# A change to a kernel

A Trainium2 kernel in Tile. Each change is traced through the code before it is run; then its result is given, and at the end why.

## The inputs

From the reference program:

~~~python
kernel_name = 'mk_gnn_ffn_d2_gnn_r16_41ebc5'
~~~

The reference program's inputs, by name, type and shape:

~~~text
x: float32 [6250, 256]
src: int32 [100000]
dst: int32 [100000]
edge_weight: float32 [100000]
L0_gnn_weight_l: float32 [256, 256]
L0_gnn_bias_l: float32 [256]
L0_gnn_weight_r: float32 [256, 256]
L0_gnn_bias_r: float32 [256]
L0_ffn_Wr: float32 [256, 8]
L0_ffn_br: float32 [8]
L0_ffn_W1: float32 [8, 256, 256]
L0_ffn_b1: float32 [8, 256]
L0_ffn_g1: float32 [8, 256]
L0_ffn_be1: float32 [8, 256]
L0_ffn_m1: float32 [8, 256]
L0_ffn_v1: float32 [8, 256]
L0_ffn_W2: float32 [8, 256, 256]
L0_ffn_b2: float32 [8, 256]
L0_ffn_g2: float32 [8, 256]
L0_ffn_be2: float32 [8, 256]
L0_ffn_m2: float32 [8, 256]
L0_ffn_v2: float32 [8, 256]
L0_ffn_Wo: float32 [8, 256, 256]
L0_ffn_bo: float32 [8, 256]
L1_gnn_weight: float32 [256, 256]
L1_gnn_bias: float32 [256]
L1_ffn_router_w: float32 [32, 256]
L1_ffn_router_b: float32 [32]
L1_ffn_W1: float32 [32, 256, 64]
L1_ffn_b1: float32 [32, 64]
L1_ffn_W2: float32 [32, 64, 256]
L1_ffn_b2: float32 [32, 256]
~~~

## The kernel

This version passes the check below. Parts that the changes do not touch are left out, as marked.

~~~python
from contextlib import ExitStack
import concourse.bass as bass
import concourse.tile as tile
from concourse import mybir
from concourse.masks import make_identity
from concourse._compat import with_exitstack
F32 = mybir.dt.float32
F32R = mybir.dt.float32r
BF = mybir.dt.bfloat16
I32 = mybir.dt.int32
AF = mybir.ActivationFunctionType
OP = mybir.AluOpType
AX = mybir.AxisListType
P = 128
N = 6250
D = 256
E = 100000
NT = 49
NLAST = N - (NT - 1) * P
NB = 4
EW = 18
CS = 8
NCOL = 2 * NT * CS
NREAL = -(-E // P)
EC = 800
RW = 18
ROWS = 5760
GC = 32
NG = EC // GC
NPAY = 5
NX0 = 8
NX1 = 32
H1 = 64
NC1 = NX1 * H1 // P
DST_PAD = 8192
SJ = 3
LAG = 10
EARLY = 2
FAR = -2.0 ** 127
SRC_PAD = 8191
NEAR = 576
LN_EPS = 1e-5
BN_EPS = 1e-3
@with_exitstack
def gnn_ffn_kernel(ctx: ExitStack, tc: tile.TileContext, a, out):
    nc = tc.nc
    const = ctx.enter_context(tc.tile_pool(name="const", bufs=1))
    dram = ctx.enter_context(tc.tile_pool(name="dram", bufs=1, space=bass.MemoryType.DRAM))
    work = ctx.enter_context(tc.tile_pool(name="work", bufs=2))
    X = const.tile([P, NT, D], F32, name="X")
    h0 = dram.tile([NT * P, D], F32, name="h0")
    h1 = dram.tile([NT * P, D], F32, name="h1")
    def across(name, pool=const):
        row = a[name]
        t = pool.tile([P, row.shape[0]], F32, name=name + "_b")
        nc.scalar.dma_start(t, bass.AP(tensor=row.tensor, offset=row.offset, ap=[[0, P], [1, row.shape[0]]]))
        return t
    ident = const.tile([P, P], F32, name="ident")
    make_identity(nc, ident)
    col = const.tile([P, P], F32, name="col")
    nc.gpsimd.iota(col, pattern=[[1, P]], base=0, channel_multiplier=0, allow_small_or_imprecise_dtypes=True)
    part = const.tile([P, 1], F32, name="part")
    nc.gpsimd.iota(part, pattern=[[0, 1]], base=0, channel_multiplier=1, allow_small_or_imprecise_dtypes=True)
    src_c = const.tile([P, NCOL], I32, name="src_c")
    val_c = const.tile([P, NCOL], F32, name="val_c")
    dl_c = const.tile([P, NCOL], F32, name="dl_c")
    bads = [const.tile([P, 1], F32, name=f"bad{i}") for i in range(2)]
    badis = [const.tile([P, 1], I32, name=f"badi{i}") for i in range(2)]
    good = const.tile([P, 1], F32, name="good")
    good1 = const.tile([P, 1], F32, name="good1")
    off = const.tile([P, 1], F32, name="off")
    which_x = const.tile([P, NX1], F32, name="which_x")
    nc.gpsimd.iota(which_x, pattern=[[1, NX1]], base=0, channel_multiplier=-1, allow_small_or_imprecise_dtypes=True)
    order = const.tile([P, NX1], F32, name="order")
    nc.gpsimd.iota(order, pattern=[[-1, NX1]], base=NX1, channel_multiplier=0, allow_small_or_imprecise_dtypes=True)
    edges_rec, edges_val = a["edges_rec"], a["edges_val"]
    sorted_ctx = ExitStack()
    kept = sorted_ctx.enter_context(tc.tile_pool(name="kept", bufs=1, side="right"))
    Z = kept.tile([P, 2, NT, NG], F32, name="Z")
    ZJ = kept.tile([P, NT, NG + 1], BF, name="ZJ")
    place = kept.tile([P, EW, NG + 1], BF, name="place")
    nc.gpsimd.iota(place, pattern=[[1, EW], [0, NG + 1]], base=0, channel_multiplier=0,
                   allow_small_or_imprecise_dtypes=True)
    sort_ctx = ExitStack()
    early = sort_ctx.enter_context(tc.tile_pool(name="early", bufs=1))
    psum = sort_ctx.enter_context(tc.tile_pool(name="psum0", bufs=1, space=bass.MemoryType.PSUM))
    pieces = early.tile([P, NPAY - 1, EC], BF, name="pieces")
    last = early.tile([P, EC], F32, name="last")
    tq = early.tile([P, NG, 4, 2, 4], BF, name="tq")
    tb = early.tile([P, EC], BF, name="tb")
    from_p = early.tile([P, NG], F32, name="from_p")
    prep_ctx = ExitStack()
    prep = prep_ctx.enter_context(tc.tile_pool(name="prep", bufs=1))
    srci = prep.tile([P, EC], I32, tag="src", name="srci")
    nc.sync.dma_start(srci, a["e_src"])
    dsti = prep.tile([P, EC], I32, name="dsti")
    nc.sync.dma_start(dsti, a["e_dst"])
    fromi = prep.tile([P, NG], I32, name="fromi")
    e_dst = a["e_dst"]
    nc.scalar.dma_start(fromi, bass.AP(tensor=e_dst.tensor, offset=e_dst.offset, ap=[[0, P], [GC, NG]]))
    vals = prep.tile([P, EC], F32, tag="val", name="vals")
    nc.sync.dma_start(vals, a["e_val"])
# ... lines 103 to 105 left out
    nc.sync.dma_start(X[:NLAST, NT - 1, :], a["x"][(NT - 1) * P:, :])
    nc.sync.dma_start(src_c, a["c_src"])
    nc.sync.dma_start(val_c, a["c_val"])
    def bits(out, of, op, by, scale=1.0):
        t = prep.tile([P, EC], I32, tag="bits", name="bits", bufs=1)
        nc.vector.tensor_scalar(t, of, by, None, op0=op)
        nc.scalar.activation(out, t, AF.Copy, scale=scale)
# ... lines 113 to 116 left out
    nc.vector.tensor_scalar(fromi, fromi, -1.0, None, op0=OP.add)
    nc.vector.tensor_scalar(from_p, fromi, float(P), None, op0=OP.mult)
    nc.vector.tensor_tensor(dsti.rearrange("p (g c) -> p g c", c=GC), dsti.rearrange("p (g c) -> p g c", c=GC),
                            fromi[:, :, None].to_broadcast([P, NG, GC]), OP.subtract)
    nc.vector.tensor_scalar(srci, srci, P - 1, None, op0=OP.bitwise_and)
    nc.vector.scalar_tensor_tensor(dsti, dsti, float(P), srci, op0=OP.mult, op1=OP.add)
    bits(pieces[:, 0, :], dsti, OP.arith_shift_right, 8, 256.0)
    bits(pieces[:, 1, :], dsti, OP.bitwise_and, 255)
# ... lines 125 to 128 left out
    wlr = early.tile([P, 2, 2, D], F32, name="wlr")
# ... lines 130 to 132 left out
    bias0r = across("L0_gnn_bias_r", early)
    nc.gpsimd.tensor_add(bias0, bias0, bias0r)
    bias1 = across("L1_gnn_bias")
    br0 = across("L0_ffn_br")
    br1 = across("L1_ffn_router_b")
    wg1 = const.tile([P, 2, D], F32, name="wg1")
    nc.scalar.dma_start(wg1, a["L1_gnn_weight"].rearrange("(k p) d -> p k d", p=P))
    def gather(pool, h, idx, ahead):
        g = pool.tile([P, D], F32, tag="g", name="g", bufs=ahead)
        nc.gpsimd.indirect_dma_start(out=g, out_offset=None, in_=h,
                                     in_offset=bass.IndirectOffsetOnAxis(ap=idx, axis=0))
        return g
    def by_weight(psum, sums, sT, t, slot=("tr", 1)):
        tr = psum.tile([P, 2, P], F32, tag=slot[0], name="tr", bufs=slot[1])
        for k in range(2):
            nc.tensor.transpose(tr[:, k, :], sums[:, k * P:(k + 1) * P], ident)
        nc.scalar.activation(sT, tr, AF.Copy)
        yield
        ph = psum.tile([P, D], F32, tag="mm", name="ph", bufs=3)
        for k in range(2):
            nc.tensor.matmul(ph, sT[:, k, :], wg1[:, k, :], start=(k == 0), stop=(k == 1))
        nc.vector.tensor_add(X[:, t, :], X[:, t, :], ph)
        yield
    def one_hots(pool, dl, j, hots):
        s = pool.tile([P, SJ, P], F32R, tag="s", name="s", bufs=hots)
        n = min(SJ, dl.shape[1] - j)
        nc.vector.tensor_tensor(s[:, :n], col[:, None, :].to_broadcast([P, n, P]),
                                dl[:, j:j + n, None].to_broadcast([P, n, P]), OP.is_equal)
        return s
    def weighted(pool, h, idx, w, ahead, parts):
        g = gather(pool, h, idx, ahead)
        m = pool.tile([P, 2, D], F32R, tag="m", name="m", bufs=parts)
        nc.scalar.activation(m[:, 0, :], g, AF.Copy, scale=w)
        nc.vector.scalar_tensor_tensor(m[:, 1, :], g, w, m[:, 0, :], op0=OP.mult, op1=OP.subtract)
        return m
    halves = {}
    def columns1(pool, psum, js, h, idx, w, bufs):
        hots, ahead, parts, few = bufs
        first = js.start == 0
        ends = []
        def summed(q, acc):
            yield
            if first and (q % 2 or q == 2 * NB):
                s = first_sums[:, q // 2, :]
            else:
                s = pool.tile([P, D], F32, tag="sums", name="sums", bufs=few)
            nc.scalar.activation(s, acc[:, 0, :], AF.Copy)
            nc.vector.tensor_add(s, s, acc[:, 1, :])
            halves[q] = s
            low, high = slice(0, P // 2), slice(P // 2, P)
            if q % 2:
                nc.vector.tensor_add(s[low], s[low], halves[q - 1][low])
            elif first:
                if 0 < q < 2 * NB:
                    nc.vector.tensor_add(halves[q - 1][high], halves[q - 1][high], s[high])
            else:
                if q == 2 * NB:
                    nc.vector.tensor_add(s, s, first_sums[:, NB, :])
                nc.vector.tensor_add(halves[q - 1][high], halves[q - 1][high], s[high])
                sT = pool.tile([P, 2, P], F32, tag="sT", name="sT", bufs=2)
                yield
                yield from by_weight(psum, halves[q - 1], sT, q // 2 - 1)
        for j in range(js.start, js.stop + (0 if first else LAG)):
            if j < js.stop:
                q, i = divmod(j + CS // 2, CS)
                opens = i == 0 or j == js.start
                done = i == CS - 1 or j == js.stop - 1
                if opens:
                    acc = psum.tile([P, 2, D], F32, tag="agg", name="acc", bufs=2)
                if (j - js.start) % SJ == 0:
                    s = one_hots(pool, dl_c, j, hots)
                m = weighted(pool, h, idx[:, j:j + 1], w[:, j:j + 1], ahead, parts)
                nc.tensor.matmul(acc, s[:, (j - js.start) % SJ, :], m, start=opens, stop=done)
                if done:
                    ends.append((j, summed(q, acc)))
            for at, steps in ends:
                if j - at in (0, 2, LAG - 4, LAG - 1):
                    next(steps, None)
            yield
        for _, steps in ends:
            for _ in steps:
                pass
        yield
    def aggregate_any(psum, h, by_dst, after=None):
        of, by = (slice(0, RW), slice(RW, 2 * RW)) if by_dst else (slice(RW, 2 * RW), slice(0, RW))
        flag = nc.values_load(badis[int(by_dst)][0:1, 0:1], min_val=0, max_val=1)
        with tc.tile_pool(name="any", bufs=1) as pool:
            with tc.If(flag > 0):
                with tc.For_i(0, ROWS, P) as r:
                    rec = pool.tile([P, 2 * RW], I32, tag="rec", name="rec", bufs=1)
                    nc.sync.dma_start(rec, edges_rec[bass.ds(r, P), :])
                    val = pool.tile([P, RW], F32, tag="val", name="val", bufs=1)
                    nc.sync.dma_start(val, edges_val[bass.ds(r, P), :])
                    at = pool.tile([P, RW], I32, tag="at", name="at", bufs=1)
                    nc.vector.tensor_scalar(at, rec[:, of], float(N - 1), None, op0=OP.min)
                    gs = [gather(pool, h, at[:, j:j + 1], RW) for j in range(RW)]
                    for t in range(NT):
                        dl = pool.tile([P, RW], F32, tag="dl", name="dl", bufs=2)
                        nc.vector.tensor_scalar(dl, rec[:, by], float(-P * t), None, op0=OP.add)
                        acc = psum.tile([P, D], F32, tag="agg", name="acc", bufs=2)
                        for j in range(RW):
                            s = pool.tile([P, P], F32, tag="s", name="s", bufs=4)
# ... lines 235 to 240 left out
                        sums = pool.tile([P, D], F32, tag="sums", name="sums", bufs=2)
                        nc.vector.tensor_copy(sums, acc)
                        sT = pool.tile([P, 2, P], F32, tag="sT", name="sT", bufs=2)
# ... lines 244 to 247 left out
    def stats(tiles):
        n = len(tiles)
        mv = work.tile([P, NB, 2], F32, tag="mv", name="mv")
        for j, t in enumerate(tiles):
            st = work.tile([P, 6], F32, tag="st", name="st", bufs=4)
            nc.vector.bn_stats(st, X[:, t, :])
            nc.vector.bn_aggr(mv[:, j, :], st)
        rstd = work.tile([P, NB], F32, tag="rstd", name="rstd")
        nc.vector.tensor_scalar(rstd[:, :n], mv[:, :n, 1], LN_EPS, None, op0=OP.add)
        nc.scalar.activation(rstd[:, :n], rstd[:, :n], AF.Sqrt)
        nc.vector.reciprocal(rstd[:, :n], rstd[:, :n])
        return mv, rstd
    def transposed(psum, xn, to):
        tr = psum.tile([P, 2, P], F32, tag="tr", name="tr", bufs=1)
        for k in range(2):
            nc.tensor.transpose(tr[:, k, :], xn[:, k * P:(k + 1) * P], ident)
        nc.scalar.activation(to, tr, AF.Copy)
    def norm(psum, t, mean, rstd, to):
        xn = work.tile([P, D], F32, tag="xn", name="xn")
        nc.vector.tensor_scalar(xn, X[:, t, :], mean, rstd, op0=OP.subtract, op1=OP.mult)
        transposed(psum, xn, to)
    def norm_t(pool, psum, tiles):
        mv, rstd = stats(tiles)
        nT = pool.tile([P, 2, NB * P], F32, tag="nT", name="nT", bufs=2)
        for j, t in enumerate(tiles):
            norm(psum, t, mv[:, j, 0:1], rstd[:, j:j + 1], nT[:, :, j * P:(j + 1) * P])
        return nT
# ... lines 275 to 279 left out
        def __init__(self, gen):
            self.gen, self.at = gen, 0
        def upto(self, n):
            while self.at < round(n, 3) - 0.99:
                next(self.gen)
                self.at += 1
    def aheads(cum, parts, rests):
        cum = cum + [cum[-1]] * 2
        out, at = [], cum[0]
        for b, rest in enumerate(rests):
            head = parts - rest
            plan = [at + (cum[b + 1] - at) * (u + 1) / head for u in range(head)]
            plan += [cum[b + 1] + (cum[b + 2] - cum[b + 1]) * (u + 1) / parts for u in range(rest)]
            at = plan[-1]
            out.append(plan)
        return out
    CB = GC // 4
    ones = early.tile([P, P], BF, name="ones")
    nc.vector.memset(ones, 1.0)
    row = early.tile([P, P], BF, name="row")
    nc.vector.memset(row, 0.0)
    nc.vector.memset(row[0:1, :], 1.0)
    def check_edges():
        dst_ci = prep.tile([P, NCOL], I32, tag="src", name="dst_ci")
        nc.sync.dma_start(dst_ci, a["c_dst"])
        lows = prep.tile([P, 4], F32, name="lows")
        highs = prep.tile([P, 2], F32, name="highs")
        wrong = prep.tile([P, 2], BF, name="wrong")
        nc.vector.tensor_reduce(lows[:, 0:1], dsti, AX.X, OP.min)
        nc.vector.tensor_reduce(highs[:, 0:1], dsti, AX.X, OP.max)
        border = prep.tile([P, NCOL + CS], F32, tag="bits", name="border")
        nc.gpsimd.iota(border, pattern=[[P // 2, 2 * NT + 1], [0, CS]], base=0, channel_multiplier=0,
                       allow_small_or_imprecise_dtypes=True)
        off_c = prep.tile([P, NCOL], F32, tag="val", name="off_c")
# ... lines 314 to 323 left out
        wrongs = psum.tile([P, 2], F32, tag="tr", name="wrongs", bufs=1)
# ... lines 325 to 327 left out
    tri = early.tile([P, P], BF, name="tri")
    nc.vector.tensor_scalar(tri, col, part, None, op0=OP.is_gt)
    rest_tri = early.tile([P, P], BF, name="rest_tri")
    nc.vector.tensor_scalar(rest_tri, col, part, None, op0=OP.is_le)
    which_t = early.tile([P, NT, 4], BF, name="which_t")
    nc.gpsimd.iota(which_t, pattern=[[1, NT], [0, 4]], base=0, channel_multiplier=0,
                   allow_small_or_imprecise_dtypes=True)
    which_q = early.tile([P, P, 4], BF, name="which_q")
    nc.gpsimd.iota(which_q, pattern=[[1, P], [0, 4]], base=0, channel_multiplier=0,
                   allow_small_or_imprecise_dtypes=True)
    ahead = early.tile([P, 8, 8], BF, name="ahead")
    nc.gpsimd.iota(ahead, pattern=[[1, 8], [-1, 8]], base=0, channel_multiplier=0,
                   allow_small_or_imprecise_dtypes=True)
    nc.vector.tensor_scalar(ahead, ahead, 0.0, None, op0=OP.is_gt)
    base_of = [early.tile([P, NT], BF, tag="base_of", name="base_of", bufs=3)]
    nc.gpsimd.memset(base_of[0], 0.0)
    full_of = [early.tile([P, NT], F32, tag="full_of", name="full_of", bufs=2)]
    nc.gpsimd.memset(full_of[0], 0.0)
    sizes = early.tile([P, NT, NG], F32, name="sizes")
    nc.gpsimd.memset(ZJ[:, :, NG], 0.0)
    def count_group(g):
        cs = slice(g * GC, (g + 1) * GC)
        tg = tb[:, cs].rearrange("p (b c) -> p b c", c=4)
        hot = early.tile([P, CB, NT, 4], BF, tag="hot", name="hot", bufs=3)
        nc.vector.tensor_tensor(hot, tg[:, :, None, :].to_broadcast([P, CB, NT, 4]),
                                which_t[:, None, :, :].to_broadcast([P, CB, NT, 4]), OP.is_equal)
        four = early.tile([P, 4, NT, 4], BF, tag="four", name="four", bufs=1)
        nc.vector.tensor_tensor(four, hot[:, :4], hot[:, 4:], OP.add)
        mine = early.tile([P, 4, NT, 2], BF, tag="mine", name="mine", bufs=2)
        nc.vector.tensor_tensor(mine, four[:, :, :, :2], four[:, :, :, 2:], OP.add)
        count = psum.tile([P, 4, NT], F32, tag="count", name="count", bufs=1)
        base = base_of.pop()
# ... lines 360 to 366 left out
        start = early.tile([P, 4, NT, 4], BF, tag="start", name="start", bufs=2)
# ... lines 368 to 370 left out
        total = early.tile([P, NT], F32, tag="total", name="total", bufs=3)
        nc.scalar.activation(total, count[:, 3, :], AF.Copy)
        return hot, start, base, total
    def settle_group(g, base, total):
        full = full_of.pop()
        nc.vector.scalar_tensor_tensor(ZJ[:, :, g], base, part, full, op0=OP.is_gt, op1=OP.add)
        wrap = early.tile([P, NT], F32, tag="wrap", name="wrap", bufs=2)
        nc.vector.tensor_scalar(wrap, total, float(P), float(-P), op0=OP.is_ge, op1=OP.mult)
        base_of.append(early.tile([P, NT], BF, tag="base_of", name="base_of", bufs=3))
        nc.vector.tensor_tensor(base_of[0], total, wrap, OP.add)
        full_of.append(early.tile([P, NT], F32, tag="full_of", name="full_of", bufs=2))
        nc.vector.scalar_tensor_tensor(full_of[0], total, float(P), full, op0=OP.is_ge, op1=OP.add)
        nc.gpsimd.tensor_sub(sizes[:, :, g], total, base)
    def place_group(g, hot, start):
        cs = slice(g * GC, (g + 1) * GC)
        same = early.tile([P, 4, 8, 8], BF, tag="same", name="same", bufs=1)
# ... lines 387 to 390 left out
        loads = early.tile([P, NPAY, CB, NT, 4], BF, tag="loads", name="loads", bufs=2)
# ... lines 392 to 394 left out
        own = early.tile([P, 2, 4, 4], BF, tag="own", name="own", bufs=2)
        picked = early.tile([P, CB, NT, 4], BF, tag="picked", name="picked", bufs=1)
# ... lines 397 to 402 left out
        pos = early.tile([P, CB, 4], F32, tag="pos", name="pos", bufs=2)
# ... lines 404 to 408 left out
        over = early.tile([P, CB, 4], F32, tag="over", name="over", bufs=2)
        nc.vector.tensor_scalar(over, pos, float(P), float(-P), op0=OP.is_ge, op1=OP.mult)
        place_b = early.tile([P, CB, 4], BF, tag="place_b", name="place_b", bufs=2)
        nc.vector.tensor_tensor(place_b, pos, over, OP.add)
        to = early.tile([P, CB, P, 4], BF, tag="to", name="to", bufs=2)
# ... lines 414 to 418 left out
        put = psum.tile([P, NPAY, NT], F32, tag="put", name="put", bufs=2)
# ... lines 420 to 422 left out
        there = early.tile([P, NPAY, NT], F32, tag="there", name="there", bufs=2)
        nc.scalar.activation(there, put, AF.Copy)
        some = early.tile([P, 2, NT], F32, tag="some", name="some", bufs=2)
# ... lines 426 to 430 left out
    def center0(tiles):
        n = len(tiles)
        mv = work.tile([P, NB, 2], F32, tag="mv", name="mv")
        for j, t in enumerate(tiles):
            st = work.tile([P, 6], F32, tag="st", name="st", bufs=4)
            nc.vector.bn_stats(st, X[:, t, :])
            nc.vector.bn_aggr(mv[:, j, :], st)
        std = work.tile([P, NB], F32, tag="std", name="std", bufs=3)
        nc.vector.tensor_scalar(std[:, :n], mv[:, :n, 1], LN_EPS, None, op0=OP.add)
        shift = work.tile([P, NB], F32, tag="shift", name="shift")
        nc.vector.tensor_scalar(shift[:, :n], mv[:, :n, 0], -1.0, None, op0=OP.mult)
        nc.scalar.activation(std[:, :n], std[:, :n], AF.Sqrt)
        xn = early.tile([P, 2, D], F32, tag="xn0", name="xn0", bufs=2)
# ... lines 444 to 446 left out
    def products0(tiles, xn, std):
        n = len(tiles)
        rstd = work.tile([P, NB], F32, tag="rstd0", name="rstd0")
        nc.vector.reciprocal(rstd[:, :n], std[:, :n])
        hs = early.tile([P, 2, 2, D], F32, tag="hs", name="hs", bufs=2)
        for j, t in enumerate(tiles):
            nT = early.tile([P, 2, P], F32, tag="nT", name="nT", bufs=2)
            transposed(psum, xn[:, j, :], nT)
            ph = psum.tile([P, 2, D], F32, tag="mm", name="ph", bufs=2)
# ... lines 456 to 477 left out
    most = early.tile([P, 2], F32, name="most")
    nc.vector.tensor_reduce(most[:, 0:1], sizes.rearrange("p t g -> p (t g)"), AX.X, OP.max)
    tot = early.tile([P, NT], F32, name="tot")
    nc.vector.scalar_tensor_tensor(tot, full_of[0], float(P), base_of[0], op0=OP.mult, op1=OP.add)
    nc.vector.tensor_reduce(most[:, 1:2], tot, AX.X, OP.max)
    nc.vector.tensor_scalar(most[:, 0:1], most[:, 0:1], float(P), None, op0=OP.is_gt)
    nc.vector.tensor_scalar(most[:, 1:2], most[:, 1:2], float(P * EW), None, op0=OP.is_gt)
    nc.vector.tensor_max(bads[0], bads[0], most[:, 0:1])
    nc.vector.tensor_max(bads[0], bads[0], most[:, 1:2])
    nc.vector.tensor_copy(badis[0], bads[0])
    nc.vector.tensor_scalar(good, bads[0], 1.0, None, op0=OP.is_lt)
    nc.vector.tensor_max(bads[1], bads[1], bads[0])
    nc.vector.tensor_copy(badis[1], bads[1])
    nc.vector.tensor_scalar(good1, bads[1], 1.0, None, op0=OP.is_lt)
    nc.vector.tensor_scalar(off, bads[1], float(DST_PAD), None, op0=OP.mult)
    nc.vector.tensor_scalar(dl_c, dl_c, off, None, op0=OP.add)
    sort_ctx.close()
    with tc.tile_pool(name="psum_any", bufs=1, space=bass.MemoryType.PSUM) as psum:
        aggregate_any(psum, h0, False)
    dense_ctx = ExitStack()
    wts = dense_ctx.enter_context(tc.tile_pool(name="weights", bufs=1))
    psum = dense_ctx.enter_context(tc.tile_pool(name="psum1", bufs=1, space=bass.MemoryType.PSUM))
    w1 = wts.tile([P, NX0, 2, D], F32, name="w1")
    w2 = wts.tile([P, NX0, 2, D], F32, name="w2")
    w1f = w1.rearrange("p e k h -> p (e k h)").rearrange("p (k h) -> p k h", k=2)
    w2f = w2.rearrange("p e k h -> p (e k) h")
    rw = wts.tile([P, 2, NX1], F32, name="rw")
    b1 = wts.tile([P, NC1], F32, name="b1")
    b2 = wts.tile([P, D], BF, name="b2")
    first_sums = wts.tile([P, NB + 1, D], F32, name="first_sums")
    late = blocks0[-1]
    LIM = late[0] * P
    NE = EARLY * GC
    with tc.tile_pool(name="layer0", bufs=1) as wp, tc.tile_pool(name="outs0", bufs=1, side="right") as wo_pool, \
            tc.tile_pool(name="psum_y0", bufs=1, space=bass.MemoryType.PSUM) as psum_y:
        wr = wp.tile([P, 2, NX0], F32, name="wr")
        nc.scalar.dma_start(wr, a["L0_ffn_Wr"].rearrange("(k p) e -> p k e", p=P))
        bo = wp.tile([P, D], F32, name="bo")
        nc.vector.memset(bo, 0.0)
        nc.scalar.dma_start(bo[:NX0, :], a["L0_ffn_bo"])
        gT = wp.tile([P, NB * P], F32, name="gT")
        nc.vector.memset(gT, 0.0)
        bn = wp.tile([P, 2, 5, 2 * NX0], F32, name="bn")
        nc.scalar.dma_start(bn, a["bn"])
        wo = wo_pool.tile([P, NX0, 2, D], F32, name="wo")
        for w, name in ((w1, "L0_ffn_W1"), (w2, "L0_ffn_W2"), (wo, "L0_ffn_Wo")):
            nc.scalar.dma_start(w.rearrange("p e k h -> p (e k) h"), a[name].rearrange("e (k p) h -> p (e k) h", p=P))
        scale = wp.tile([P, 2, 2 * NX0], F32, name="scale")
        shift = wp.tile([P, 2, 2 * NX0], F32, name="shift")
# ... lines 527 to 533 left out
        def edges0(tiles):
            n = len(tiles)
            both = wp.tile([P, NB, EW], F32, tag="of_z", name="both", bufs=6)
            w = wp.tile([P, NB, EW], F32, tag="of_z", name="w", bufs=6)
            for i in range(0, n, 2):
                u = min(2, n - i)
                ts = slice(tiles[i], tiles[i] + u)
                at = wp.tile([P, 2, EW, NG + 1], BF, tag="at", name="at", bufs=1)
                nc.vector.tensor_tensor(at[:, :u], ZJ[:, ts, None, :].to_broadcast([P, u, EW, NG + 1]),
                                        place[:, None].to_broadcast([P, u, EW, NG + 1]), OP.is_equal)
                for z, o in ((Z[:, 0], both), (Z[:, 1], w)):
                    there = wp.tile([P, 2, EW, NG], F32, tag="there", name="there", bufs=1)
                    nc.vector.tensor_tensor(there[:, :u], at[:, :u, :, :NG],
                                            z[:, ts, None, :].to_broadcast([P, u, EW, NG]), OP.mult)
                    nc.vector.tensor_reduce(o[:, i:i + u], there[:, :u], AX.X, OP.add)
            nc.vector.tensor_scalar(w[:, :n], w[:, :n], good, None, op0=OP.mult)
            bothi = wp.tile([P, NB, EW], I32, tag="bothi", name="bothi")
            nc.vector.tensor_copy(bothi[:, :n], both[:, :n])
            idx = wp.tile([P, NB, EW], I32, tag="idx", name="idx", bufs=3)
            nc.vector.tensor_scalar(idx[:, :n], bothi[:, :n], 7, None, op0=OP.arith_shift_right)
            nc.vector.tensor_scalar(idx[:, :n], idx[:, :n], float(N - 1), 0.0, op0=OP.min, op1=OP.max)
            nc.vector.tensor_scalar(bothi[:, :n], bothi[:, :n], P - 1, None, op0=OP.bitwise_and)
            dl = wp.tile([P, NB, EW], F32, tag="dl", name="dl", bufs=3)
            nc.vector.tensor_copy(dl[:, :n], bothi[:, :n])
            return idx, dl, w
        nblk = len(blocks0)
        edges = [edges0(blocks0[0]), edges0(blocks0[1])]
        def aggregate0():
            for b, tiles in enumerate(blocks0):
                idx, dl, w = edges[b]
                for i, t in enumerate(tiles):
                    acc = psum.tile([P, 2, D], F32, tag="agg", name="acc", bufs=2)
                    for j in range(EW):
                        if j % SJ == 0:
                            s = one_hots(wp, dl[:, i, :], j, 3)
                        m = weighted(wp, h0, idx[:, i, j:j + 1], w[:, i, j:j + 1], 12, 6)
                        nc.tensor.matmul(acc, s[:, j % SJ, :], m, start=(j == 0), stop=(j == EW - 1))
                        if j == EW - 1:
                            for half in range(2):
                                nc.vector.tensor_add(X[:, t, :], X[:, t, :], acc[:, half, :])
                        yield
            for _ in columns1(wp, psum, range(NE), h1[:LIM, :], idx_e, w_e, (3, 12, 6, 2)):
                yield
            while True:
                yield
        def begin0(tiles):
            n = len(tiles)
            nw = n * P
            nT = norm_t(wp, psum, tiles)
            pl = psum.tile([P, NB, NX0], F32, tag="tr", name="pl", bufs=1)
            for j in range(n):
                for k in range(2):
                    nc.tensor.matmul(pl[:, j, :], nT[:, k, j * P:(j + 1) * P], wr[:, k, :],
                                     start=(k == 0), stop=(k == 1))
            gate = work.tile([P, NB, NX0], F32, tag="gate", name="gate")
            top = work.tile([P, NB], F32, tag="top", name="top")
            g, m = gate[:, :n, :], top[:, :n]
            nc.vector.tensor_tensor(g, pl[:, :n, :], br0[:, None, :].to_broadcast([P, n, NX0]), OP.add)
            nc.vector.tensor_reduce(m, g, AX.X, OP.max)
            nc.vector.tensor_tensor(g, g, m[:, :, None].to_broadcast([P, n, NX0]), OP.subtract)
            nc.scalar.activation(g, g, AF.Exp)
            nc.vector.tensor_reduce(m, g, AX.X, OP.add)
            nc.vector.reciprocal(m, m)
            nc.vector.tensor_tensor(g, g, m[:, :, None].to_broadcast([P, n, NX0]), OP.mult)
            pg = psum.tile([NX0, NB * P], F32, tag="tr", name="pg", bufs=1)
            for j in range(n):
                nc.tensor.transpose(pg[:, j * P:(j + 1) * P], gate[:, j, :], ident)
            nc.scalar.activation(gT[:NX0, :nw], pg[:, :nw], AF.Copy)
            for j, t in enumerate(tiles):
                py = psum_y.tile([P, D], F32, tag="y", name="py", bufs=2)
                nc.tensor.matmul(py, gT[:, j * P:(j + 1) * P], bo, start=True, stop=True)
                nc.vector.tensor_add(X[:, t, :], X[:, t, :], py)
            return tiles, nT, gate
        def hidden0(layer, block, e, src):
            nw = len(block[0]) * P
            hT = wp.tile([P, 2, NB * P], F32, tag=f"hT{layer}", name="hT", bufs=2)
            for m in range(2):
                ph = psum.tile([P, NB * P], F32, tag="mm", name="ph", bufs=3)
                for k in range(2):
                    nc.tensor.matmul(ph[:, :nw], (w1, w2)[layer][:, e, k, m * P:(m + 1) * P], src[:, k, :nw],
                                     start=(k == 0), stop=(k == 1))
                c = 2 * e + m
                nc.scalar.activation(hT[:, m, :nw], ph[:, :nw], AF.Relu,
                                     bias=shift[:, layer, c:c + 1], scale=scale[:, layer, c:c + 1])
            return hT
        def outs0(block, e, hT):
            tiles, _, gate = block
            for j, t in enumerate(tiles):
                py = psum_y.tile([P, D], F32, tag="y", name="py", bufs=2)
                for k in range(2):
                    nc.tensor.matmul(py, hT[:, k, j * P:(j + 1) * P], wo[:, e, k, :],
                                     start=(k == 0), stop=(k == 1))
                nc.vector.scalar_tensor_tensor(X[:, t, :], py, gate[:, j, e:e + 1], X[:, t, :],
                                               op0=OP.mult, op1=OP.add)
        def end0(tiles):
            n = len(tiles)
            mv, rstd = stats(tiles)
            hs = wp.tile([P, NB, D], F32, tag="hs", name="hs", bufs=1)
            for j, t in enumerate(tiles):
                nc.vector.tensor_scalar(hs[:, j, :], X[:, t, :], mv[:, j, 0:1], rstd[:, j:j + 1],
                                        op0=OP.subtract, op1=OP.mult)
            nc.sync.dma_start(h1[tiles[0] * P:(tiles[0] + n) * P, :].rearrange("(t p) d -> p t d", p=P),
                              hs[:, :n, :])
            for t in tiles:
                nc.vector.tensor_add(X[:, t, :], X[:, t, :], bias1)
            return hs
        def small1():
            nc.sync.dma_start(rw, a["router_t"].rearrange("(k p) e -> p k e", p=P))
            nc.sync.dma_start(b1, a["b1_t"])
            b2f = wp.tile([P, D], F32, tag="hs", name="b2f", bufs=1)
            nc.vector.memset(b2[3 * NX1:, :], 0.0)
            for i in range(3):
                nc.sync.dma_start(b2f[i * NX1:(i + 1) * NX1, :], a["L1_ffn_b2"])
            for i in range(3):
                own = slice(i * NX1, (i + 1) * NX1)
                for _ in range(i):
                    nc.vector.tensor_copy(b2[own, :], b2f[own, :])
                    nc.vector.tensor_sub(b2f[own, :], b2f[own, :], b2[own, :])
                nc.vector.tensor_copy(b2[own, :], b2f[own, :])
        def load1(k, half):
            if k == 0:
                x = a["L1_ffn_W1"][:, half * P:(half + 1) * P, :].rearrange("e p h -> p e h")
                nc.sync.dma_start(w1f[:, half, :].rearrange("p (e h) -> p e h", h=H1), x)
            else:
                cs = slice(half * NC1 // 2, (half + 1) * NC1 // 2)
                x = a["L1_ffn_W2"].rearrange("e h d -> (e h) d").rearrange("(c p) d -> p c d", p=P)
                nc.sync.dma_start(w2f[:, cs, :], x[:, cs, :])
        idx_e = wp.tile([P, NE], I32, name="idx_e")
        w_e = wp.tile([P, NE], F32, name="w_e")
        def early_columns():
            nc.vector.tensor_scalar(w_e, src_c[:, :NE], float(LIM), None, op0=OP.is_lt)
            nc.vector.tensor_tensor(w_e, w_e, val_c[:, :NE], OP.mult)
            nc.vector.tensor_scalar(idx_e, src_c[:, :NE], float(LIM - 1), None, op0=OP.min)
        n_late = len(late)
        wo_f = wo.rearrange("p e k h -> p (e k h)")
        mats = [wo_f[:, i * NEAR:(i + 1) * NEAR] for i in range(n_late)]
        near = wo_f[:, n_late * NEAR:(n_late + 1) * NEAR]
        def missing():
            nc.gpsimd.iota(near, pattern=[[1, NEAR]], base=0, channel_multiplier=0,
                           allow_small_or_imprecise_dtypes=True)
            ts = slice(late[0], late[0] + n_late)
            shape = [P, n_late, EARLY, EARLY]
            at = wp.tile(shape, F32, name="at_m")
            nc.vector.tensor_tensor(at, ZJ[:, ts, None, :EARLY].to_broadcast(shape),
                                    place[:, None, :EARLY, :EARLY].to_broadcast(shape), OP.is_equal)
            both = wp.tile([P, n_late, EARLY], F32, name="both_m")
            w = wp.tile([P, n_late, EARLY], F32, name="w_m")
            for z, o in ((Z[:, 0], both), (Z[:, 1], w)):
                there = wp.tile(shape, F32, tag="there_m", name="there_m", bufs=1)
                nc.vector.tensor_tensor(there, at, z[:, ts, None, :EARLY].to_broadcast(shape), OP.mult)
                nc.vector.tensor_reduce(o, there, AX.X, OP.add)
            nc.vector.tensor_scalar(w, w, good1, None, op0=OP.mult)
            w_r = wp.tile([P, n_late, EARLY], F32R, name="w_r")
            nc.vector.tensor_copy(w_r, w)
            rest = wp.tile([P, n_late, EARLY], F32, name="rest_m")
            nc.vector.tensor_tensor(rest, w, w_r, OP.subtract)
            high = wp.tile([P, n_late, EARLY], F32, name="high_m")
            nc.vector.tensor_copy(high, w_r)
            bothi = wp.tile([P, n_late, EARLY], I32, name="bothi_m")
            nc.vector.tensor_copy(bothi, both)
            dsti = wp.tile([P, n_late, EARLY], I32, name="dsti_m")
            nc.vector.tensor_scalar(dsti, bothi, 7, None, op0=OP.arith_shift_right)
            nc.vector.tensor_scalar(bothi, bothi, P - 1, None, op0=OP.bitwise_and)
            dst = wp.tile([P, n_late, EARLY], F32, name="dst_m")
            nc.vector.tensor_copy(dst, dsti)
            dl = wp.tile([P, n_late, EARLY], F32, name="dl_m")
# ... lines 700 to 702 left out
            for i in range(n_late):
                pms = [psum.tile([P, 4 * P], F32, tag="mm", name="pm", bufs=3),
                       psum.tile([P, wide], F32, tag="tr", name="pm_tr", bufs=1)]
                for c in range(EARLY):
                    to = wp.tile([P, NEAR], F32R, tag="there", name="to_m", bufs=1)
                    nc.vector.tensor_scalar(to, near, dst[:, i, c:c + 1], None, op0=OP.is_equal)
                    of = wp.tile([P, 2, P], F32R, tag="s", name="of_m", bufs=3)
                    nc.vector.tensor_scalar(of[:, 0, :], col, dl[:, i, c:c + 1], high[:, i, c:c + 1],
                                            op0=OP.is_equal, op1=OP.mult)
                    nc.vector.tensor_scalar(of[:, 1, :], col, dl[:, i, c:c + 1], rest[:, i, c:c + 1],
                                            op0=OP.is_equal, op1=OP.mult)
                    for u in range(2):
                        flags = {"start": c == 0 and u == 0, "stop": c == EARLY - 1 and u == 1}
                        nc.tensor.matmul(pms[0], of[:, u, :], to[:, :4 * P], **flags)
                        nc.tensor.matmul(pms[1], of[:, u, :], to[:, 4 * P:], **flags)
                nc.scalar.activation(mats[i][:, :4 * P], pms[0], AF.Copy)
                nc.scalar.activation(mats[i][:, 4 * P:], pms[1], AF.Copy)
                yield
        def add_missing(hs, fs):
            corr = psum.tile([P, 2, D], F32, tag="mm", name="corr", bufs=3)
            for u, f in enumerate(fs):
                rows = min(P, NEAR - f * P)
                for i in range(n_late):
                    nc.tensor.matmul(corr[:rows, u, :], mats[i][:, f * P:f * P + rows], hs[:, i, :],
                                     start=(i == 0), stop=(i == n_late - 1))
                nc.vector.tensor_add(first_sums[:rows, f, :], first_sums[:rows, f, :], corr[:rows, u, :])
# ... lines 729 to 731 left out
        head = 2
        plans[-1] = [cum[-1] + NE * max(0, u + 1 - head) / (2 * NX0 - 1 - head) for u in range(2 * NX0 - 1)]
        plans[-1] += [cum[-1] + NE + 1]
        sums.upto(cum[0])
        block = begin0(blocks0[0])
        first = hidden0(0, block, 0, block[1])
        for b in range(nblk):
            final = b + 1 == nblk
            for e in range(NX0):
                if e == 0 and b + 2 < nblk:
                    edges.append(edges0(blocks0[b + 2]))
                if e == (0 if final else 1) and b > 0:
                    end0(blocks0[b - 1])
# ... lines 745 to 751 left out
                sums.upto(plans[b][2 * e])
                second = hidden0(1, block, e, first)
                if e + 1 < NX0:
                    first = hidden0(0, block, e + 1, block[1])
                elif not final:
                    first = hidden0(0, after, 0, after[1])
# ... lines 758 to 760 left out
                sums.upto(plans[b][2 * e + 1])
                outs0(block, e, second)
                if final and e == 6:
                    next(fill)
                if e == NX0 - 3 and not final:
                    after = begin0(blocks0[b + 1])
            if not final:
                block = after
        for _ in fill:
            pass
# ... lines 771 to 774 left out
        for t in blocks1[0]:
            sT = wp.tile([P, 2, P], F32, tag="hT0", name="sT", bufs=2)
            firsts.append(by_weight(psum, first_sums[:, t, :], sT, t, ("agg", 2) if t else ("tr", 1)))
            next(firsts[-1])
        for part in firsts:
            next(part)
        add_missing(hs, (3, 4))
    sorted_ctx.close()
    with tc.tile_pool(name="layer1", bufs=1, reuse_waits="tile") as wp, \
            tc.tile_pool(name="psum_y1", bufs=1, space=bass.MemoryType.PSUM, reuse_waits="tile") as psum_y:
        sel_x = wp.tile([P, NX1, H1], BF, name="sel")
        sel = sel_x.rearrange("q (c s) i -> q c (s i)", s=2)
        nought = wp.tile([P, 2 * D], BF, name="nought")
        done = []
        def begin1(pool, tiles):
            n = len(tiles)
            nw = n * P
            nT = norm_t(pool, psum, tiles)
            pl = psum.tile([P, NB, NX1], F32, tag="tr", name="pl", bufs=1)
            for j in range(n):
                for k in range(2):
                    nc.tensor.matmul(pl[:, j, :], nT[:, k, j * P:(j + 1) * P], rw[:, k, :],
                                     start=(k == 0), stop=(k == 1))
            hot = work.tile([P, NB, NX1], F32, tag="hot", name="hot")
            top = work.tile([P, NB], F32, tag="top", name="top")
            g, m = hot[:, :n, :], top[:, :n]
            nc.vector.tensor_tensor(g, pl[:, :n, :], br1[:, None, :].to_broadcast([P, n, NX1]), OP.add)
            nc.vector.tensor_reduce(m, g, AX.X, OP.max)
            nc.vector.tensor_tensor(g, g, m[:, :, None].to_broadcast([P, n, NX1]), OP.is_equal)
            nc.vector.tensor_tensor(g, g, order[:, None, :].to_broadcast([P, n, NX1]), OP.mult)
            nc.vector.tensor_reduce(m, g, AX.X, OP.max)
            nc.vector.tensor_tensor(g, g, m[:, :, None].to_broadcast([P, n, NX1]), OP.is_equal)
            hots = work.tile([P, NB, P // NX1, NX1], F32, tag="hots", name="hots", bufs=1)
            nc.scalar.activation(hots[:, :n], g[:, :, None, :].to_broadcast([P, n, P // NX1, NX1]), AF.Copy)
            pg = psum.tile([P, NB * P], F32, tag="tr", name="pg", bufs=1)
            for j in range(n):
                turned = nc.tensor.transpose(pg[:, j * P:(j + 1) * P], hots[:, j], ident)
            hotT = pool.tile([P, NB * P], BF, tag="hotT", name="hotT", bufs=2)
            done[:] = [turned, nc.scalar.activation(hotT[:, :nw], pg[:, :nw], AF.Copy)]
            cold = pool.tile([P, NB * P], BF, tag="cold", name="cold", bufs=2)
            done.append(nc.vector.tensor_scalar(cold[:, :nw], pg[:, :nw], 0.5, None, op0=OP.is_lt))
            return nT, hotT, cold, nw
        def hidden1(pool, block, c):
            nT, _, cold, nw = block
            ph = psum.tile([P, NB * P], F32, tag="mm", name="ph", bufs=3)
            for k in range(2):
                nc.tensor.matmul(ph[:, :nw], w1f[:, k, c * P:(c + 1) * P], nT[:, k, :nw],
                                 start=(k == 0), stop=False)
            nc.tensor.matmul(ph[:, :nw], sel[:, c, :], cold[:, :nw], start=False, stop=True)
            hm = pool.tile([P, NB * P], F32, tag="hm", name="hm", bufs=4)
            nc.scalar.activation(hm[:, :nw], ph[:, :nw], AF.Relu, bias=b1[:, c:c + 1])
            return hm
        def outs1(block, c, now, py, n):
            for i in range(0, n, 2) if c == 0 else ():
                nc.tensor.matmul(py[:, i:i + 2, :], nought[:, :P], nought, start=True, stop=True)
            for j in range(n):
                cols = slice(j * P, (j + 1) * P)
                if c == 0:
                    nc.tensor.matmul(py[:, j, :], block[1][:, cols], b2, start=False, stop=False,
                                     skip_group_check=True)
                nc.tensor.matmul(py[:, j, :], now[:, cols], w2f[:, c, :], start=False, stop=(c == NC1 - 1),
                                 skip_group_check=True)
        def end1(pool, tiles, py):
            n = len(tiles)
            o = pool.tile([P, NB, D], F32, tag="hs", name="o", bufs=2)
            for j, t in enumerate(tiles):
                nc.vector.scalar_tensor_tensor(o[:, j, :], py[:, j, :], 0.0, X[:, t, :], op0=OP.max, op1=OP.add)
            t = tiles[0]
            m = min(N - t * P, n * P) // P
            if m:
                nc.sync.dma_start(out[t * P:(t + m) * P, :].rearrange("(t p) d -> p t d", p=P), o[:, :m, :])
            if m < n:
                nc.sync.dma_start(out[(t + m) * P:, :], o[:NLAST, m, :])
        with tc.tile_pool(name="flow1", bufs=1, reuse_waits="tile") as flow:
            sums = Stream(columns1(flow, psum, range(NE, NREAL), h1, src_c, val_c, (5, EW + 6, 12, 4)))
            cum = [0] + [min(CS * (2 * tiles[-1] + 2) + CS // 2, NREAL) + LAG - NE for tiles in blocks1[1:]]
            plans = aheads(cum, 2 * NC1, [4] + [8] * (len(blocks1) - 1))
            block = begin1(flow, blocks1[0])
            behind = ExitStack()
            for ins in done:
                behind.enter_context(tc.issue_after(ins.ins))
            nc.vector.tensor_scalar(sel_x, which_x[:, :, None].to_broadcast([P, NX1, H1]), 0.0, FAR,
                                    op0=OP.is_equal, op1=OP.mult)
            nc.vector.memset(nought, 0.0)
            hm = hidden1(flow, block, 0)
            for b, tiles in enumerate(blocks1):
                n = len(tiles)
                last = b + 1 == len(blocks1)
                py = psum_y.tile([P, NB, D], F32, tag="y", name="py", bufs=1)
                mine = block
                for c in range(NC1):
                    sums.upto(plans[b][2 * c])
                    now = hm
                    if c + 1 < NC1:
                        hm = hidden1(flow, block, c + 1)
                    elif not last:
                        block = after
                        hm = hidden1(flow, block, 0)
                    sums.upto(plans[b][2 * c + 1])
                    if b == 0 and c == 3:
# ... lines 875 to 879 left out
        with tc.tile_pool(name="slow1", bufs=1) as flow:
            def again():
                for t in range(NT):
                    block = begin1(flow, [t])
                    py = psum_y.tile([P, NB, D], F32, tag="y", name="py", bufs=1)
                    for c in range(NC1):
                        outs1(block, c, hidden1(flow, block, c), py, 1)
                    end1(flow, [t], py)
            aggregate_any(psum, h1, True, again)
    dense_ctx.close()
def _arrays(i):
# ... lines 891 to 896 left out
    def padded(v, n, value):
        return np.concatenate([v, np.full(n - v.shape[0], value, v.dtype)])
    src = padded(i["src"], ROWS * RW, 0).reshape(ROWS, RW)
    dst = padded(i["dst"], ROWS * RW, DST_PAD).reshape(ROWS, RW)
# ... lines 901 to 910 left out
    arrays["b1_t"] = i["L1_ffn_b1"].reshape(NC1, P).T
    return {k: np.ascontiguousarray(v) for k, v in arrays.items()}
def kernel(**inputs):
    import concourse.bacc as bacc
    from concourse.bass_utils import run_bass_kernel_spmd
    nc = bacc.Bacc("TRN2", target_bir_lowering=False, num_devices=1)
    arrays = _arrays(inputs)
    args = {k: nc.dram_tensor(f"in_{k}_dram", v.shape, mybir.dt.from_np(v.dtype), kind="ExternalInput").ap()
            for k, v in arrays.items()}
    out = nc.dram_tensor("out_0_dram", (N, D), F32, kind="ExternalOutput").ap()
    with tile.TileContext(nc) as tc:
        gnn_ffn_kernel(tc, args, out)
    r = run_bass_kernel_spmd(nc, [{f"in_{k}_dram": v for k, v in arrays.items()}], core_ids=[0])
    return r.results[0]["out_0_dram"]
~~~

## The check

Each version is built for the chip and then run in the instruction-level simulator with its race detector on. The run must end, and the outputs must be finite and agree with the reference within bounds. A version can fail by a data race, a semaphore race, a deadlock, NaN or inf, wrong values, a read of memory that it has not written, or a refusal by the build. The simulator fills memory that was never written with NaN and refuses most reads of bytes that still belong to an earlier tile. Tile gives a tile its slot at its first write; tiles of one tag take their slots in the order in which the code first writes them, while other ready work may be reordered; a deadlock over slots is found when the kernel is built.

## Change 1, to the kernel above

~~~diff
--- before.py
+++ after.py
@@ -36,7 +36,6 @@
 SJ = 3
 LAG = 10
 EARLY = 2
-FAR = -2.0 ** 127
 SRC_PAD = 8191
 NEAR = 576
 LN_EPS = 1e-5
@@ -69,8 +68,10 @@
     good = const.tile([P, 1], F32, name="good")
     good1 = const.tile([P, 1], F32, name="good1")
     off = const.tile([P, 1], F32, name="off")
-    which_x = const.tile([P, NX1], F32, name="which_x")
-    nc.gpsimd.iota(which_x, pattern=[[1, NX1]], base=0, channel_multiplier=-1, allow_small_or_imprecise_dtypes=True)
+    to_expert = const.tile([P, P], BF, name="to_expert")
+    nc.gpsimd.memset(to_expert, 0.0)
+    nc.gpsimd.iota(to_expert[:NX1, :].rearrange("q (s i) -> q s i", s=2), pattern=[[-1, 2], [0, H1]], base=0,
+                   channel_multiplier=1, allow_small_or_imprecise_dtypes=True)
     order = const.tile([P, NX1], F32, name="order")
     nc.gpsimd.iota(order, pattern=[[-1, NX1]], base=NX1, channel_multiplier=0, allow_small_or_imprecise_dtypes=True)
     edges_rec, edges_val = a["edges_rec"], a["edges_val"]
@@ -572,7 +573,7 @@
                             for half in range(2):
                                 nc.vector.tensor_add(X[:, t, :], X[:, t, :], acc[:, half, :])
                         yield
-            for _ in columns1(wp, psum, range(NE), h1[:LIM, :], idx_e, w_e, (3, 12, 6, 2)):
+            for _ in columns1(wp, psum, range(NE), h1[:LIM, :], src_c, val_c, (3, 12, 6, 2)):
                 yield
             while True:
                 yield
@@ -658,12 +659,10 @@
                 cs = slice(half * NC1 // 2, (half + 1) * NC1 // 2)
                 x = a["L1_ffn_W2"].rearrange("e h d -> (e h) d").rearrange("(c p) d -> p c d", p=P)
                 nc.sync.dma_start(w2f[:, cs, :], x[:, cs, :])
-        idx_e = wp.tile([P, NE], I32, name="idx_e")
-        w_e = wp.tile([P, NE], F32, name="w_e")
         def early_columns():
-            nc.vector.tensor_scalar(w_e, src_c[:, :NE], float(LIM), None, op0=OP.is_lt)
-            nc.vector.tensor_tensor(w_e, w_e, val_c[:, :NE], OP.mult)
-            nc.vector.tensor_scalar(idx_e, src_c[:, :NE], float(LIM - 1), None, op0=OP.min)
+            nc.vector.scalar_tensor_tensor(val_c[:, :NE], src_c[:, :NE], float(LIM), val_c[:, :NE],
+                                           op0=OP.is_lt, op1=OP.mult)
+            nc.vector.tensor_scalar(src_c[:, :NE], src_c[:, :NE], float(LIM - 1), None, op0=OP.min)
         n_late = len(late)
         wo_f = wo.rearrange("p e k h -> p (e k h)")
         mats = [wo_f[:, i * NEAR:(i + 1) * NEAR] for i in range(n_late)]
@@ -782,8 +781,6 @@
     sorted_ctx.close()
     with tc.tile_pool(name="layer1", bufs=1, reuse_waits="tile") as wp, \
             tc.tile_pool(name="psum_y1", bufs=1, space=bass.MemoryType.PSUM, reuse_waits="tile") as psum_y:
-        sel_x = wp.tile([P, NX1, H1], BF, name="sel")
-        sel = sel_x.rearrange("q (c s) i -> q c (s i)", s=2)
         nought = wp.tile([P, 2 * D], BF, name="nought")
         done = []
         def begin1(pool, tiles):
@@ -811,18 +808,21 @@
                 turned = nc.tensor.transpose(pg[:, j * P:(j + 1) * P], hots[:, j], ident)
             hotT = pool.tile([P, NB * P], BF, tag="hotT", name="hotT", bufs=2)
             done[:] = [turned, nc.scalar.activation(hotT[:, :nw], pg[:, :nw], AF.Copy)]
-            cold = pool.tile([P, NB * P], BF, tag="cold", name="cold", bufs=2)
-            done.append(nc.vector.tensor_scalar(cold[:, :nw], pg[:, :nw], 0.5, None, op0=OP.is_lt))
-            return nT, hotT, cold, nw
+            pe = psum.tile([P, NB * P], F32, tag="tr", name="pe", bufs=1)
+            nc.tensor.matmul(pe[:, :nw], to_expert, hotT[:, :nw], start=True, stop=True)
+            whose = pool.tile([P, NB * P], BF, tag="whose", name="whose", bufs=2)
+            done.append(nc.vector.tensor_copy(whose[:, :nw], pe[:, :nw]))
+            return nT, hotT, whose, nw
         def hidden1(pool, block, c):
-            nT, _, cold, nw = block
+            nT, _, whose, nw = block
             ph = psum.tile([P, NB * P], F32, tag="mm", name="ph", bufs=3)
             for k in range(2):
                 nc.tensor.matmul(ph[:, :nw], w1f[:, k, c * P:(c + 1) * P], nT[:, k, :nw],
-                                 start=(k == 0), stop=False)
-            nc.tensor.matmul(ph[:, :nw], sel[:, c, :], cold[:, :nw], start=False, stop=True)
+                                 start=(k == 0), stop=(k == 1))
             hm = pool.tile([P, NB * P], F32, tag="hm", name="hm", bufs=4)
             nc.scalar.activation(hm[:, :nw], ph[:, :nw], AF.Relu, bias=b1[:, c:c + 1])
+            nc.vector.scalar_tensor_tensor(hm[:, :nw], whose[:, :nw], 2.0 * c, hm[:, :nw],
+                                           op0=OP.is_equal, op1=OP.mult)
             return hm
         def outs1(block, c, now, py, n):
             for i in range(0, n, 2) if c == 0 else ():
@@ -853,8 +853,6 @@
             behind = ExitStack()
             for ins in done:
                 behind.enter_context(tc.issue_after(ins.ins))
-            nc.vector.tensor_scalar(sel_x, which_x[:, :, None].to_broadcast([P, NX1, H1]), 0.0, FAR,
-                                    op0=OP.is_equal, op1=OP.mult)
             nc.vector.memset(nought, 0.0)
             hm = hidden1(flow, block, 0)
             for b, tiles in enumerate(blocks1):
~~~

### Trace

1. The diff in its order.
- `FAR` is deleted.
- `which_x` (const, fp32 [P,32], 128 B) becomes `to_expert` (const, bf16 [P,128], 256 B), with a GpSimd memset and iota.
- `aggregate0` passes `src_c, val_c` to `columns1` in place of `idx_e, w_e`.
- `idx_e` and `w_e` (256 B each in layer0) go. `early_columns` rewrites columns 0..63 of `val_c` and `src_c` in place.
- `sel_x` (4096 B in layer1) goes.
- `begin1` swaps `cold` for a PSUM tile `pe` (tag "tr") and an SBUF tile `whose`.
- `hidden1` loses the bf16 matmul on `sel` and gains a Vector mask on `hm`.
- The instruction that filled `sel_x` goes.

2. `to_expert`. `nc.gpsimd.memset(to_expert, 0.0)` writes all 128 rows. The iota then writes rows 0..31 seen as [32,2,64], pattern `[[-1, 2], [0, H1]]`, channel multiplier 1. Entry (q, s*64+i) is q - s, so row 0 holds 0 then -1, row 17 holds 17 then 16, and row 31 holds 31 then 30. All are exact in bf16. The free size is 2*64 = 128, the whole row. Negative and zero steps with a bf16 output already occur in `ahead` and `which_q`. The two GpSimd writes touch the same tile, and Tile records the dependency, so the later write lands over the earlier. No byte stays unwritten.

3. `pe`. `nc.tensor.matmul(pe[:, :nw], to_expert, hotT[:, :nw], start=True, stop=True)` computes lhsT.T @ rhs, so pe[m,n] = sum over q of to_expert[q,m] * hotT[q,n].
Does the fourfold copy in `hots` count an expert four times? `hots` is [P, NB, 4, 32], and after the transpose hotT row 32r+e holds the one-hot of e for r = 0..3. Rows 32..127 of `to_expert` are zero, so only r = 0 counts. Hence pe[m,n] = expert(n) - m//64. The one-hot is unique, because `order` multiplies the ties by different numbers and a second max picks one. The zero rows meet 0 or 1 in hotT, never unwritten bytes, since the activation writes all 128 partitions of `hotT[:, :nw]`.

4. The mask. `w1f[:, k, c * P:(c + 1) * P]` has column e*64+h, so output partition m of chunk c belongs to expert 2c + m//64. The mask tests pe == 2c, i.e. expert == 2c + m//64.
First chunk: c=0, m=0..63 is expert 0, and m=64..127 needs pe = 0 = expert - 1, so expert 1. Middle: c=7, m=70 needs expert 15. Last: c=15, 30 = expert - s, so experts 30 and 31. `whose` holds -1..31, exact in bf16. Relu before a multiply by 0 or 1 gives the same values as the former huge negative term before Relu. The bias is inside the Relu and is masked with it.

5. Does the group in `ph` still close? Two matmuls remain, `start=(k == 0), stop=(k == 1)`. The first clears the bits and the second adds. The removed third matmul carried the stop, and it has moved to k=1.

6. Operand legality. The mask runs on Vector with in0 `whose` bf16 SBUF, scalar 2.0*c, in1 and out `hm` fp32 SBUF; both inputs start at partition 0. `tensor_copy(whose, pe)` has one PSUM input and an SBUF output. `pe` is 512 fp32, one 2 KiB bank, the size of `pg`. In-place use of `hm` is element for element. The mask waits on the ScalarE write, and `outs1` reads `hm` after the mask; Tile tracks both.

7. Can tag "tr" with bufs=1 deadlock? Code order in `begin1` is: transposes, `pl`, `pg`, then `pe`. `pe` needs `pg` released, and its only reader is now the activation into `hotT`, which `pe`'s matmul needs anyway. Transposes of a later `by_weight` come after `pe` and wait for the `whose` copy, which needs nothing from them. No cycle.
The `done` list holds `turned`, the activation and the copy. The `issue_after` edges fall on instructions traced later, while the `pe` matmul was traced before. The Vector memset of `nought` queues behind the copy, the copy behind the matmul, the matmul behind the activation. That chain has no return edge.

8. Lifetime of `whose`, bufs=2: it is held through `hidden1` of chunk 15, as `cold` was, while `after` holds the second slot. `hm` keeps 4 slots; at most `now` and the next `hm` are live.

9. In-place `early_columns`. NE = 2*32 = 64. Quoted: `scalar_tensor_tensor(val_c[:, :NE], src_c[:, :NE], float(LIM), val_c[:, :NE], op0=OP.is_lt, op1=OP.mult)`, then the min on `src_c`. The weight uses the unclamped source, because the clamp comes second; reversed it would keep every weight. The values are below 8192, exact in fp32. Mixed int32 and fp32 inputs are converted on read.
Is any original column 0..63 needed later? The layer-1 stream is `columns1(flow, psum, range(NE, NREAL), h1, src_c, val_c, ...)`, with indices from 64 up. `missing` takes the late edges from `Z` and `ZJ`, and `aggregate_any` reads `edges_rec`. `check_edges` precedes layer0, and its unseen lines could read `src_c` only before the rewrite.

10. Does `columns1` read after the rewrite? The call of `early_columns` is in omitted lines. In the passing code `idx_e` had no other printed writer, so its write must precede the first gather in the trace; the same call still does. A repeat call would be harmless: clamped sources pass the test and leave `val_c` alone. Column j of both arrays is indexed from 0 in both versions.

11. Removed names. Printed lines have no other use of `FAR`, `which_x`, `sel`, `idx_e` or `w_e`. Omitted lines cannot be checked. `again` calls `begin1(flow, [t])` with nw=128; its pool "slow1" makes its own `whose`, and `to_expert` is in const, alive throughout.

12. Space in the sort phase, where only const grows. With 32-byte rounding: const 64480 (with `to_expert` 256), kept 13344, early about 113800, prep 13024, work about 5920, together about 210592 B against about 208 KiB = 212992 B, by the SBUF page of the Trainium skill. The growth is 128 B net. Tiles in omitted lines are uncounted, so the margin is about 2.4 KB at best. Layer0 shrinks by 384 B net and layer1 by about 4 KB.

13. Weighing. No certain fault was found. The riskiest new access is the in-place clamp of `src_c`, closed by `range(NE, NREAL)`; next is `pe` in tag "tr", closed by the activation that both frees `pg` and feeds the matmul. Remaining doubt lies in the tight space and the omitted lines. The forecast is a pass.

Verdict before the run: it passes the check (chance of passing: 87 in 100).

### Result

The version passed the check. It also gave the right result on a Trainium2 chip.

## Why change 1 passed

A near version was refused by the build:

~~~text
ValueError: Not enough space for pool "outs0" with 16 kb per partition, max_allocated=0 in MemoryType.SB. There was 15.875 kb per partition left
  Pool allocated at kernel.py:512
  line 922, in kernel: gnn_ffn_kernel(tc, args, out)
~~~

From that version to this one:

~~~diff
--- before.py
+++ after.py
@@ -574,5 +574,5 @@
                                 nc.vector.tensor_add(X[:, t, :], X[:, t, :], acc[:, half, :])
                         yield
-            for _ in columns1(wp, psum, range(NE), h1[:LIM, :], idx_e, w_e, (3, 12, 6, 2)):
+            for _ in columns1(wp, psum, range(NE), h1[:LIM, :], src_c, val_c, (3, 12, 6, 2)):
                 yield
             while True:
@@ -660,10 +660,8 @@
                 x = a["L1_ffn_W2"].rearrange("e h d -> (e h) d").rearrange("(c p) d -> p c d", p=P)
                 nc.sync.dma_start(w2f[:, cs, :], x[:, cs, :])
-        idx_e = wp.tile([P, NE], I32, name="idx_e")
-        w_e = wp.tile([P, NE], F32, name="w_e")
         def early_columns():
-            nc.vector.tensor_scalar(w_e, src_c[:, :NE], float(LIM), None, op0=OP.is_lt)
-            nc.vector.tensor_tensor(w_e, w_e, val_c[:, :NE], OP.mult)
-            nc.vector.tensor_scalar(idx_e, src_c[:, :NE], float(LIM - 1), None, op0=OP.min)
+            nc.vector.scalar_tensor_tensor(val_c[:, :NE], src_c[:, :NE], float(LIM), val_c[:, :NE],
+                                           op0=OP.is_lt, op1=OP.mult)
+            nc.vector.tensor_scalar(src_c[:, :NE], src_c[:, :NE], float(LIM - 1), None, op0=OP.min)
         n_late = len(late)
         wo_f = wo.rearrange("p e k h -> p (e k h)")
~~~

The place most likely to break is the SBUF space in layer0, where "outs0" holds only `wo`, 8·2·256·4 = 16384 B per partition. In `const`, `to_expert` takes 256 B where `which_x` took 128 B, so that phase needs 128 B more. The near version kept `idx_e` and `w_e`, and its message gives 15.875 kb left against 16 kb: 128 B short, exactly that growth. So the kernel before the change likely had nothing to spare there.

The lines that differ remove `idx_e` and `w_e` (64·4 = 256 B each, 512 B together) from layer0, a net change of 384 B less than before. Since the near version lacked 128 B, this leaves about 384 B spare. The rule, that pools open together must fit the partition, comes from the message.

Reusing `src_c` and `val_c` is safe for values: `scalar_tensor_tensor(val_c[:, :NE], src_c[:, :NE], float(LIM), val_c[:, :NE], ...)` tests the source before `OP.min` clamps it, and the later stream is `columns1(flow, psum, range(NE, NREAL), ...)`, which starts at column 64. The mask is right because `pe` holds expert - s and `whose` is compared with `2.0 * c`.

The trace in hindsight. The forecast was right. Step 12 decided it for space with "Layer0 shrinks by 384 B net" (512 - 128 = 384), but it added up only the sort phase (210592 B) and never saw that layer0 was the full phase, so the in-place rewrite was not recognised as necessary. Steps 2 to 4 and 9 closed the values. Steps 9, 10 and 11 leaned on left-out lines: what `check_edges` reads, where `early_columns` is called, and other uses of removed names. The pass settles that space fits and that no removed name is used where it would fail; the chip's right result was also reported for this version.

To carry over. When a change enlarges a tile in a pool open for the whole kernel, even by 128 B, add up every later phase that shares SBUF, and when scratch tiles are replaced by in-place writes, check that the test reads the old value first and that later reads start past the overwritten columns.
